# A change to a kernel

A Trainium2 kernel in raw Bass. Each change is traced through the code before it is run; then its result is given, and at the end why.

## The inputs

From the reference program:

~~~python
kernel_name = 'mk_lm_tower_d1_tok_ids1024_r4_c0cdb6'
~~~

The reference program's inputs, by name, type and shape:

~~~text
x: int32 [4, 1024]
L0_tok_coeff_weight: float32 [50257, 4]
L0_tok_base_embed_weight: float32 [4, 256]
L0_tok_lang_bias: float32 [4, 256]
L0_attn_Wv: float32 [256, 256]
L0_attn_bv: float32 [256]
L0_attn_Wo: float32 [256, 256]
L0_attn_bo: float32 [256]
L0_ffn_moe_router: float32 [256, 8]
L0_ffn_moe_w13: float32 [8, 256, 1024]
L0_ffn_moe_w2: float32 [8, 512, 256]
~~~

## The kernel

This version passes the check below. Parts that the changes do not touch are left out, as marked.

~~~python
from contextlib import ExitStack
import concourse.bass as bass
from concourse import mybir
F32 = mybir.dt.float32
BF16 = mybir.dt.bfloat16
F16 = mybir.dt.float16
I32 = mybir.dt.int32
U32 = mybir.dt.uint32
ALU = mybir.AluOpType
ACT = mybir.ActivationFunctionType
X = mybir.AxisListType.X
ds = bass.ds
P = 128
NBATCH, S, D = 4, 1024, 256
T = NBATCH * S
NT = T // P
# ... lines 17 to 21 left out
E, FF = 8, 512
# ... lines 23 to 28 left out
NJ = D // DK
NR = S // NJ
ETILES = 2 * T // P + E
ECOLS = ETILES + 2
# ... lines 33 to 38 stand in the diff
GITEMS = 4 * 2 * KT
GQUADS = GITEMS // 4
ITEMS = GROUPS * GITEMS
# ... lines 42 to 47 left out
        self.eng, self.sem, self.n = eng, sem, 0
# ... lines 49 to 57 left out
def weights_phase(nc, g, ins, sem, tmp):
    PS = g.PS
# ... lines 60 to 74 left out
    gathered, x_in = g.gathered, g.x_in
    BC, BCT, M5T, KMOV, MMASK, MREP = range(1, 7)
    paired, pairs_copied = sem("w_paired"), sem("w_pairs_copied")
    dve_out = sem("w_dve_out")
    with nc.Block() as block:
        @block.sync
        def _(sp):
            sp.dma_start(g.xi[:], ins["x_t"]).then_inc(x_in, 16)
            sp.dma_start(base_s[:], ins["bases"]).then_inc(small_in, 16)
            sp.dma_start(lb_s[:], ins["lbias"]).then_inc(small_in, 16)
            for n in range(NB):
                sp.dma_start(cst_s[n:n + 1, :], ins["lbias"][2:3, :]).then_inc(small_in, 16)
            sp.dma_start(bv_s[:], ins["bv_col"]).then_inc(small_in, 16)
            sp.dma_start(wvT_s[:], ins["wvT"].rearrange("(c p) e -> p c e", p=P)).then_inc(wv_in, 16)
            sp.dma_start(g.woT_s[:], ins["woT"].rearrange("(c p) e -> p c e", p=P)).then_inc(wo_in, 16)
            sp.wait_ge(const_ready, 1)
            sp.dma_start(g.resid[XC0 - 1:XC0, :], ins["bo"]).then_inc(ex_in, 16)
            sp.wait_ge(dve_out, BC)
            sp.dma_start(g.resid[XC0:XROWS, :], bt[:]).then_inc(ex_in, 16)
            sp.wait_ge(ex_in, 32)
        @block.gpsimd
        def _(pool):
            step = Chain(pool, pool_step)
            pool.wait_ge(x_in, 16)
            for t in range(NT):
                pool.indirect_dma_start(g.cw[:, t, :], None, ins["coeff"],
                                        bass.IndirectOffsetOnAxis(g.xi[:, t:t + 1].bitcast(U32), 0)).then_inc(gathered, 16)
                if t == 0:
                    step(pool.memset(g.ident[:], 0.0))
                    step(pool.affine_select(g.ident[:], g.ident[:], [[-1, P]], ALU.not_equal, 1.0, 0, 1))
                    step(pool.tensor_copy(g.identb[:], g.ident[:]))
                    step(pool.tensor_copy(g.identh[:], g.ident[:]))
                    step(pool.memset(head_mask[:], 1.0))
                    step(pool.affine_select(head_mask[:], head_mask[:], [[P, 2], [-DK, H]], ALU.is_ge, 0.0, 0, 1))
                    step(pool.affine_select(head_mask[:], head_mask[:], [[-P, 2], [DK, H]], ALU.is_ge, 0.0, DK - 1, -1))
                    step(pool.iota(mod_i[:], [[1, P]], P, -1))
                    step(pool.memset(g.resid[:], 0.0))
                    step(pool.memset(g.kr[:], 0.0))
                    ones_at = g.kr[0:H].rearrange("p (h r) -> p h r", h=H)[:, :, 0:NSPLIT * NA]
                    ones_at = ones_at.rearrange("p h (s n) -> p h s n", n=NA)[:, :, :, NB]
                    step(pool.affine_select(ones_at, ones_at, [[-1, H], [0, NSPLIT]], ALU.not_equal, 1.0, 0, 1))
                    pool.iota(g.iota_p[:], [[0, 1]], 0, 1).then_inc(const_ready, 1)
            pool.wait_ge(gathered, 16 * NT)
        @block.vector
        def _(dve):
            link = Chain(dve, dve_step)
            def give(instruction):
                instruction.then_inc(dve_out, 1)
# ... lines 123 to 133 left out
            dve.wait_ge(dve_out, BCT)
# ... lines 135 to 138 left out
            dve.wait_ge(dve_out, M5T)
# ... lines 140 to 179 left out
        def _(pe):
            pe.wait_ge(const_ready, 1)
            pe.wait_ge(dve_out, BC)
# ... lines 183 to 185 left out
            pe.wait_ge(dve_out, BCT)
# ... lines 187 to 198 left out
            pe.wait_ge(dve_out, KMOV)
# ... lines 200 to 206 left out
            pe.wait_ge(dve_out, MMASK)
# ... lines 208 to 211 left out
            pe.wait_ge(dve_out, MREP)
# ... lines 213 to 215 left out
        def _(act):
            copy_pairs(act, g, range(0, PAIRS_EARLY), 0, paired, pairs_copied)
# ... lines 218 to 226 left out
def copy_pairs(act, g, ks, bank, paired, copied):
    for i, k in enumerate(ks):
        act.wait_ge(paired, i + 1)
        act.copy(g.pair[:, k, :], g.PS[:, bank + i, :]).then_inc(copied, 1)
def tokens_phase(nc, g, sem, tmp):
    PS = g.PS
    tmax, csum, quad = tmp("tmax", [P, NT]), tmp("csum", [P, NT]), tmp("quad", [P, NT, NB, NB])
    var, t1, rstd = tmp("var", [P, NT]), tmp("t1", [P, NT]), tmp("rstd", [P, NT])
# ... lines 235 to 240 left out
    dve_step, dve_out, act_step, pe_step = sem("t_dve_step"), sem("t_dve_out"), sem("t_act_step"), sem("t_pe_step")
# ... lines 242 to 245 left out
    UT = NT // 8
# ... lines 247 to 249 left out
    with nc.Block() as block:
        @block.sync
        def _(sp):
            sp.wait_ge(xq_ready, 1)
            for b in range(NBATCH):
                sp.wait_ge(ak_copied[b % 2], b // 2 + 1)
                sp.dma_start(g.xq[0:32, S * b:S * b + S], g.ak[0:32, S * b:S * b + S]).then_inc(xq_in, 16)
            sp.wait_ge(xq_in, 16 * NBATCH)
        @block.vector
        def _(dve):
            link = Chain(dve, dve_step)
            def give(instruction):
                instruction.then_inc(dve_out, 1)
            link(dve.tensor_reduce(tmax[:], g.cw[:], X, ALU.max))
            give(dve.tensor_tensor(g.cw[:], g.cw[:], tmax[:].unsqueeze(2).to_broadcast([P, NT, NB]), ALU.subtract))
            def own_times_a(n):
                dve.wait_ge(u_mm, n + 1)
                tiles = slice(UT * n, UT * n + UT)
                dve.tensor_tensor(u_a[:, tiles], PS[:, 4 + n % 4, 0:UT * H * NA].rearrange("p (t h n) -> p t h n", t=UT, n=NA),
                                  g.xtok[:, tiles, XR0:XC0].unsqueeze(2).to_broadcast([P, UT, H, NA]), ALU.mult).then_inc(u_times_a, 1)
            dve.wait_ge(act_step, 1)
# ... lines 271 to 280 left out
            dve.wait_ge(act_step, 2)
# ... lines 282 to 285 left out
            dve.wait_ge(dve_out, XTOK)
# ... lines 287 to 303 left out
            for n in range(0, 4, 2):
                dve.wait_ge(ak_mm, n + 1)
                dve.tensor_copy(g.ak[:, S * n:S * n + S], PS[:, n, :].bitcast(BF16)).then_inc(ak_copied[0], 1)
# ... lines 307 to 314 left out
            dve.wait_ge(dve_out, GMAX)
# ... lines 316 to 328 left out
        def _(act):
            act.wait_ge(dve_out, SUBMAX)
            act.activation(g.cw[:], g.cw[:], ACT.Exp).then_inc(act_step, 1)
            act.activation(gall[0:1, 0:1], g.ident[0:1, 0:1], ACT.Sqrt)
            act.wait_ge(dve_out, VAR)
            act.activation(rstd[:], var[:], ACT.Sqrt).then_inc(act_step, 1)
            copy_pairs(act, g, range(PAIRS_EARLY, KT), 4, paired, pairs_copied)
            for n in range(1, 8, 2):
                act.wait_ge(xT_mm, n + 1)
                act.copy(g.xT[:, 512 * n:512 * n + 512], PS[0:XROWS, n, :]).then_inc(xT_copied[1], 1)
            for n in range(1, 4, 2):
                act.wait_ge(ak_mm, n + 1)
                act.copy(g.ak[:, S * n:S * n + S], PS[:, n, :].bitcast(BF16)).then_inc(ak_copied[1], 1)
        @block.gpsimd
        def _(pool):
            step = Chain(pool, pool_step)
            pool.memset(g.xq[:], 1.0).then_inc(xq_ready, 1)
            pool.memset(g.va[:], 0.0).then_inc(va_zeroed, 1)
            step(pool.memset(g.fold_sel[:], 0.0))
            picks = g.fold_sel[:].rearrange("p (c s r) -> p c s r", c=2, s=4)
# ... lines 349 to 354 stand in the diff
            pairs = g.iota_i[:, 0:2 * KT].rearrange("p (k t) -> p k t", k=2)
            step(pool.iota(pairs, [[1, 2], [2 * P, KT]], 1, 2))
            step(pool.tensor_copy(g.pair_no[:], pairs))
        @block.tensor
        def _(pe):
# ... lines 360 to 370 left out
            pe.wait_ge(dve_out, XTOK)
# ... lines 372 to 377 left out
            pe.wait_ge(dve_out, AKREP)
# ... lines 379 to 386 left out
            pe.wait_ge(dve_out, DMAX)
# ... lines 388 to 390 left out
            pe.wait_ge(dve_out, GMAX)
            pe.transpose(PS[0:1, 1, 0:H], gmax[:, 0:1], g.ident[0:H, 0:H]).then_inc(pe_step, 1)
def row_maxima_phase(nc, g, sem, tmp):
    PS = g.PS
# ... lines 395 to 397 left out
    zeroed, replicated, u_mm, u_copied = sem("rm_zeroed"), sem("rm_replicated"), sem("rm_u_mm"), sem("rm_u_copied")
    tile_in, scored, maxed, negated = sem("rm_tile_in"), sem("rm_scored"), sem("rm_maxed"), sem("rm_negated")
    turned, taken = sem("rm_turned"), sem("rm_taken")
    with nc.Block() as block:
        @block.sync
        def _(sp):
            needed = sp.value_load(g.flag[0:1, 0:1], min_val=0, max_val=1)
            with sp.If(needed > 0):
                sp.wait_ge(zeroed, 2)
                for k in range(4):
                    sp.dma_start(xTr[32 * k:32 * k + NA, :], g.xT[XR0:XC0, 0:T]).then_inc(replicated, 16)
                sp.wait_ge(replicated, 64)
        @block.vector
        def _(dve):
            needed = dve.value_load(g.flag[0:1, 0:1], min_val=0, max_val=1)
            with dve.If(needed > 0):
                dve.sem_inc(u_copied, FREE)
                dve.sem_inc(maxed, FREE)
                dve.memset(xTr[:], 0.0).then_inc(zeroed, 1)
                dve.memset(u_s[:], 0.0).then_inc(zeroed, 1)
                dve.wait_ge(zeroed, 2)
                with dve.Fori(0, NBATCH) as b:
                    with dve.Fori(0, KT) as q:
                        t = b * KT + q
                        dve.wait_ge(u_mm, t + FREE)
                        dve.tensor_copy(xtile[:, 0, :], g.xT[:, ds(t * P, P)]).then_inc(tile_in, 1)
                        dve.wait_ge(u_mm, t + 1 + FREE)
                        dve.wait_ge(scored, t * H + FREE)
# ... lines 426 to 429 left out
                        for h in range(H):
                            dve.wait_ge(scored, t * H + h + 1 + FREE)
                            m = 2 + 2 * (h % 2)
                            dve.tensor_reduce(rmax[:, ds(t, 1), h], PS[:, m:m + 2, :].rearrange("p b k -> p (b k)").unsqueeze(1), X, ALU.max).then_inc(maxed, 1)
                dve.wait_ge(maxed, NT * H + FREE)
# ... lines 435 to 449 left out
        def _(pe):
            needed = pe.value_load(g.flag[0:1, 0:1], min_val=0, max_val=1)
            with pe.If(needed > 0):
                pe.sem_inc(u_mm, FREE)
                pe.sem_inc(scored, FREE)
                pe.wait_ge(replicated, 64)
                with pe.Fori(0, NBATCH) as b:
                    with pe.Fori(0, KT) as q:
                        t = b * KT + q
                        pe.wait_ge(tile_in, t + 1)
                        pe.wait_ge(u_copied, t + FREE)
# ... lines 461 to 464 left out
                        pe.wait_ge(u_copied, t + 1 + FREE)
                        for h in range(H):
                            m = 2 + 2 * (h % 2)
                            pe.wait_ge(maxed, t * H + max(h - 1, 0) + FREE)
# ... lines 469 to 477 left out
def attention_phase(nc, g, sem, tmp):
    PS = g.PS
# ... lines 480 to 485 left out
    scores_ready, exp_done, summed = sem("scores_ready"), sem("exp_done"), sem("a_summed")
# ... lines 487 to 493 left out
    with nc.Block() as block:
        @block.tensor
        def _(pe):
# ... lines 497 to 516 left out
            def sums(quad):
                grp, kt, c, _ = place(4 * quad)
# ... lines 519 to 525 left out
                last.then_inc(summed, 1)
# ... lines 527 to 557 left out
        def _(pool):
            pool.memset(g.z_blk[:], 0.0)
        @block.scalar
        def _(act):
            for u in range(UNITS):
                act.wait_ge(scores_ready, u + 1)
                if u >= RING:
                    act.wait_ge(summed, (WIDE * (u - RING) + WIDE - 1) // 4 + 1)
                n, buf, at = len(unit_items(u)), WIDE * (u % BUFS), WIDE * (u % RING)
                act.activation(prob[:, at:at + n, :].rearrange("p n q -> p (n q)"),
                               PS[:, buf:buf + n, :].rearrange("p c q -> p (c q)"), ACT.Exp).then_inc(exp_done, 1)
        @block.vector
        def _(dve):
            def query_features(grp, half):
# ... lines 572 to 575 left out
                dve.scalar_tensor_tensor(ures[:], u1[:], g.part_c[:, 0:1], PS[:, UB, :], ALU.mult, ALU.add).then_inc(u_read, 1)
# ... lines 577 to 581 left out
                dve.scalar_tensor_tensor(qf[:, grp % 2, 512 * half:512 * half + 512], u2[:], g.part_c[:, 1:2], ures[:],
                                         ALU.mult, ALU.add).then_inc(qf_ready, 1)
                dve.wait_ge(qf_ready, n + 1)
            def fold_out(grp):
# ... lines 586 to 588 left out
                dve.reciprocal(rden[:], sums[:, :, :, NB]).then_inc(rden_step, 1)
# ... lines 590 to 598 left out
            for grp in range(GROUPS):
# ... lines 600 to 602 left out
                    query_features(grp + 1, 0)
                    query_features(grp + 1, 1)
                dve.wait_ge(summed, GQUADS * (grp + 1))
# ... lines 606 to 612 stand in the diff
    def copy_blocks(copy, eng, i):
        for b in range(NBATCH):
            eng.wait_ge(zT_mm, b + 1)
            for jp in range(2):
                r = NR * i + 32 * jp
                src = PS[32 * i:32 * i + 32, 2 * (b % 2):2 * (b % 2) + 2, :].rearrange("p c (k q r) -> p (c k) q r", k=4, q=2)
# ... lines 619 to 625 stand in the diff
                b, k = t // KT, t % KT
                if b >= 2 and k == 0:
                    pe.wait_ge(zT_copied[0], b - 1)
                    pe.wait_ge(zT_copied[1], b - 1)
                last = pe.transpose(PS[0:NR, 2 * (b % 2) + k // 4, P * (k % 4):P * (k % 4) + P],
                                    g.z[:, b, 2 * k:2 * k + 2].rearrange("p h j n -> p (h j n)"), g.ident[:])
                if k == KT - 1:
                    last.then_inc(zT_mm, 1)
            for t in range(NT):
                k, bank = t % KT, 4 + t % 4
                pe.wait_ge(zT_copied[0], t // KT + 1)
                pe.wait_ge(zT_copied[1], t // KT + 1)
                if t >= 4:
                    pe.wait_ge(h_copied, t - 3)
                pe.matmul(PS[:, bank, 0:D], g.xT[:, P * t:P * t + P], g.resid[:], start=True, stop=False)
                pe.matmul(PS[:, bank, 0:D], g.z_blk[:, t, :], g.pair[:, k, 0:D], start=False, stop=True).then_inc(h_mm, 1)
        @block.scalar
        def _(act):
            copy_blocks(act.copy, act, 0)
        @block.vector
        def _(dve):
            link = Chain(dve, dve_step)
            copy_blocks(dve.tensor_copy, dve, 1)
            for t in range(NT):
                dve.wait_ge(h_mm, t + 1)
                dve.tensor_tensor(g.h1[:, t, :], PS[:, 4 + t % 4, 0:D], g.pair[:, t % KT, D:2 * D], ALU.add).then_inc(h_copied, 1)
                if t >= 1:
                    dve.wait_ge(h_copied, t)
                    dve.bn_stats(stats[:, t - 1, :], g.h1[:, t - 1, :]).then_inc(h_stats, 1)
            dve.wait_ge(h_copied, NT)
            dve.bn_stats(stats[:, NT - 1, :], g.h1[:, NT - 1, :]).then_inc(h_stats, 1)
            dve.wait_ge(h_stats, NT)
            dve.tensor_tensor(g.mean[:], stats[:, :, 1], stats[:, :, 4], ALU.add)
            dve.tensor_tensor(g.var[:], stats[:, :, 2], stats[:, :, 5], ALU.add)
            link(dve.tensor_tensor(mean_d[:], stats[:, :, 1], stats[:, :, 4], ALU.subtract))
            dve.tensor_scalar(g.mean[:], g.mean[:], -0.5, None, ALU.mult)
            dve.tensor_scalar(g.var[:], g.var[:], 1.0 / D, None, ALU.mult)
            link(dve.tensor_tensor(mean_d[:], mean_d[:], mean_d[:], ALU.mult))
            link(dve.tensor_scalar(mean_d[:], mean_d[:], 0.25, EPS, ALU.mult, ALU.add))
            dve.tensor_tensor(g.var[:], g.var[:], mean_d[:], ALU.add)
def routing_phase(nc, g, router, w13, w2, sem, tmp):
    PS = g.PS
    XB, WB = 4, 4
    xn, x_parts, xnT = tmp("xn", [P, XB, D]), tmp("x_parts", [P, 2, XB, 2, D], F16), tmp("xnT", [P, 2, 2, P])
    w_raw = tmp("w_raw", [P, WB, 2 * FF])
    t1, rstd, rt_s = tmp("t1_2", [P, NT]), tmp("rstd2", [P, NT]), tmp("rt_s", [P, 2, E])
    logits, top, top_i = tmp("logits", [P, NT, E]), tmp("top", [P, NT, 8]), tmp("top_i", [P, NT, 8], U32)
# ... lines 673 to 675 left out
    tiles_i, tiles = tmp("tiles_i", [P, E], I32), tmp("tiles", [P, E])
    first, shift = [tmp(f"first{i}", [P, E]) for i in range(4)], tmp("shift", [P, E])
    pos, pos_i, pos_r, pos_j = (tmp("pos", [P, 2, NT]), tmp("pos_i", [P, 2, 2, NT], I32), tmp("pos_r", [P, 2, NT]),
# ... lines 679 to 684 stand in the diff
    w_in, w_hi, w_lo = [sem(f"w_in{k}") for k in range(WB)], sem("w_hi"), sem("w_lo")
# ... lines 686 to 692 stand in the diff
            pieces.append((w13[e, P * c:P * c + P, :], g.w13_p[:, 0, c, e, :], g.w13_p[:, 1, c, e, :], None))
        pieces.append((w2[e].rearrange("(c p) d -> p c d", p=P), g.w2_p[:, 0, :, e, :], g.w2_p[:, 1, :, e, :], 4))
# ... lines 695 to 697 left out
    with nc.Block() as block:
        @block.sync
        def _(sp):
            sp.dma_start(rt_s[:], router.rearrange("(c p) e -> p c e", p=P)).then_inc(rt_in, 16)
            loaded = 0
            for q in range(NT // XB + 1):
                last = min(len(pieces), WB + (XB * q) // 3 if q < NT // XB else len(pieces))
                for n in range(loaded, last):
                    if n >= WB:
                        sp.wait_ge(w_lo, n - WB + 1)
                    sp.dma_start(raw(n), pieces[n][0]).then_inc(w_in[n % WB], 16)
                loaded = last
# ... lines 710 to 719 stand in the diff
                pool.wait_ge(w_hi, n + 1)
                pool.tensor_tensor(pieces[n][2], raw(n), pieces[n][1], ALU.subtract).then_inc(w_lo, 1)
        @block.scalar
        def _(act):
            def weights(n):
                act.wait_ge(w_in[n % WB], 16 * (n // WB + 1))
                act.copy(pieces[n][1], raw(n)).then_inc(w_hi, 1)
            def turned_copy(t):
                act.wait_ge(xn_turned, t + 1)
                if t >= 2:
                    act.wait_ge(l_mm, t - 1)
                act.copy(xnT[:, t % 2].rearrange("p c q -> p (c q)"), PS[:, t % 2, 0:2 * P]).then_inc(xnT_copied, 1)
            act.activation(rstd[:], g.var[:], ACT.Sqrt).then_inc(act_step, 1)
            for t in range(NT):
                act.wait_ge(xn_ready, t + 1)
                q = t // XB
                if t % XB == 0 and q >= 2:
                    act.wait_ge(x_stored[q % 2], 16 * (q // 2))
                act.copy(x_parts[:, q % 2, t % XB, 0, :], xn[:, t % XB, :]).then_inc(hi_ready, 1)
                if t >= 1:
                    turned_copy(t - 1)
                if t % 3 == 2:
# ... lines 742 to 748 stand in the diff
        def _(pe):
            def logit(t):
# ... lines 751 to 765 left out
            pe.wait_ge(dve_out, ROWTOT)
            pe.matmul(PS[:, 0, 0:E], g.tri[:], tiles[:], start=True, stop=True)
            pe.matmul(PS[:, 1, 0:E], g.ones[:], tiles[:], start=True, stop=True).then_inc(pe_step, 1)
# ... lines 769 to 774 left out
        def _(dve):
            link = Chain(dve, dve_step)
            def give(instruction):
                instruction.then_inc(dve_out, 1)
            def low_part(t):
                dve.wait_ge(hi_ready, t + 1)
                parts = x_parts[:, t // XB % 2, t % XB]
                dve.tensor_tensor(parts[:, 1, :], xn[:, t % XB, :], parts[:, 0, :], ALU.subtract).then_inc(lo_ready, 1)
            dve.wait_ge(act_step, 1)
# ... lines 784 to 786 left out
            for t in range(NT):
                if t >= XB:
                    dve.wait_ge(xn_turned, t - XB + 1)
                    dve.wait_ge(lo_ready, t - XB + 1)
                dve.tensor_scalar(xn[:, t % XB, :], g.h1[:, t, :], rstd[:, t:t + 1], g.mean[:, t:t + 1],
                                  ALU.mult, ALU.add).then_inc(xn_ready, 1)
# ... lines 793 to 796 left out
            dve.wait_ge(l_mm, NT)
            link(dve.tensor_copy(logits[:].rearrange("p t e -> p (t e)"), PS[:, 3, 0:NT * E]))
# ... lines 799 to 805 stand in the diff
            link(dve.tensor_copy(top_f[:], top_i[:, :, 0:2].rearrange("p t k -> p k t")))
            for k in range(2):
# ... lines 808 to 810 left out
            link(dve.tensor_tensor(chosen[:], picked[:, 0].rearrange("p t e -> p e t"),
                                   picked[:, 1].rearrange("p t e -> p e t"), ALU.add))
            src, step = chosen, 1
            while step < NT:
                dst = count[(step.bit_length() - 1) % 2]
                dve.tensor_copy(dst[:, :, 0:step], src[:, :, 0:step])
                link(dve.tensor_tensor(dst[:, :, step:], src[:, :, step:], src[:, :, 0:NT - step], ALU.add))
                src, step = dst, 2 * step
# ... lines 819 to 827 stand in the diff
            link(dve.tensor_scalar(tiles_i[:], tiles_i[:], 7, None, ALU.logical_shift_right))
            link(dve.tensor_copy(tiles[:], tiles_i[:]))
            src = tiles
            for i, step in enumerate((1, 2, 4)):
                dve.tensor_copy(first[i][:, 0:step], src[:, 0:step])
                link(dve.tensor_tensor(first[i][:, step:], src[:, step:], src[:, 0:E - step], ALU.add))
                src = first[i]
            link(dve.tensor_tensor(first[3][:], src[:], tiles[:], ALU.subtract))
            link(dve.scalar_tensor_tensor(shift[:], first[3][:], float(P), PS[:, 0, 0:E], ALU.mult, ALU.add))
            link(dve.tensor_tensor(place[:], place[:], shift[:].unsqueeze(2).to_broadcast([P, E, NT]), ALU.add))
# ... lines 838 to 853 left out
            for e in range(1, E):
                link(dve.scalar_tensor_tensor(te_f[:, e % 2, :], g.iota_r[:, 0:ECOLS], first[3][:, e:e + 1],
                                              te_f[:, (e + 1) % 2, :], ALU.is_ge, ALU.add))
            link(dve.tensor_scalar(shift[0:1, 0:1], first[2][0:1, E - 1:E], float(USUAL), None, ALU.is_gt))
            dve.tensor_copy(g.more[:], shift[0:1, 0:1])
            link(dve.tensor_copy(g.tile_expert[:, 1:ECOLS + 1], te_f[0:1, (E - 1) % 2, :]))
            dve.tensor_copy(g.tile_expert[:, 0:1], g.tile_expert[:, 1:2])
            dve.wait_ge(hot_used, 2 * NT)
            slot = PS[:, 2, 0:NBATCH * ECOLS].rearrange("p (b j) -> p b j", b=NBATCH)
            for b in range(NBATCH):
                last = dve.tensor_scalar(filled[:, b, :], slot[:, b, :], 0.0, float(2 * S * b - 4 * T - 1), ALU.is_gt, ALU.mult)
            link(last)
# ... lines 866 to 884 stand in the diff
    def steps(eng, body, end):
        more = eng.value_load(g.more[0:1, 0:1], min_val=0, max_val=1)
# ... lines 887 to 894 left out
    with nc.Block() as block:
        @block.sync
        def _(sp):
            sp.sem_inc(y_free, FREE + 1)
            def relay(i):
                for k in range(2):
                    sp.wait_ge(y_out[k], i * 16 + 16)
                    sp.sem_inc(y_free, 1)
            def end(tiles):
                pass
            steps(sp, relay, end)
        @block.gpsimd
        def _(pool):
            def gather(j):
# ... lines 909 to 924 stand in the diff
                        scatter(j - 5)
            def end(tiles):
                for m in range(tiles - 3, tiles):
                    scatter(m)
                for k in range(2):
                    pool.wait_ge(y_out[k], 16 * (tiles // 2))
# ... lines 931 to 938 left out
        def _(pe):
            def turn_x(k, arrived, copied):
                pe.wait_ge(xs_in[k], arrived)
# ... lines 942 to 946 left out
            def up(k, e, copied, free):
                pe.wait_ge(x_copied, copied)
                pe.wait_ge(hid_ready, free)
# ... lines 950 to 956 left out
            def turn_hidden(k, ready, free):
                pe.wait_ge(hid_ready, ready)
                pe.wait_ge(hidT_ready, free)
# ... lines 960 to 965 left out
            def down(k, e, ready, free):
                pe.wait_ge(hidT_ready, ready)
                pe.wait_ge(y_copied, free)
# ... lines 969 to 977 left out
            pe.sem_inc(hid_turned, FREE)
            pe.sem_inc(y_mm, FREE)
            pe.wait_ge(zeroed, 2)
# ... lines 981 to 990 left out
            def end(tiles):
                down(1, expert(tiles), tiles + FREE, tiles - 1 + FREE)
            steps(pe, body, end)
        @block.scalar
        def _(act):
            def copy_x(k, turned, used):
                act.wait_ge(x_turned, turned)
                if used is not None:
                    act.wait_ge(up_mm, used)
                act.copy(xsT[:, k].rearrange("p c q -> p (c q)"), PS[:, XB, :].bitcast(F16)[:, 0:4 * P]).then_inc(x_copied, 1)
            def silu(k, up_done, free):
# ... lines 1002 to 1011 stand in the diff
            silu(0, 1, FREE)
            def body(i):
                for k in range(2):
# ... lines 1015 to 1023 stand in the diff
            def hidden(k, n, free):
                dve.wait_ge(silu_done, n + 1)
                dve.wait_ge(hid_turned, free)
                dve.tensor_tensor(hid[:], act_s[:, k, :], PS[:, up_bank(k) + 1, :], ALU.mult).then_inc(hid_step, 1)
                dve.wait_ge(hid_step, n * 2 + 1)
                dve.tensor_copy(hid_p[:, k, 0, :], hid[:]).then_inc(hid_step, 1)
                dve.wait_ge(hid_step, n * 2 + 2)
                dve.tensor_tensor(hid_p[:, k, 1, :], hid[:], hid_p[:, k, 0, :], ALU.subtract).then_inc(hid_ready, 1)
                dve.wait_ge(hid_ready, n + 1 + FREE)
            dve.memset(xs[:], 0.0).then_inc(zeroed, 1)
            dve.memset(hidT[:], 0.0).then_inc(zeroed, 1)
            dve.sem_inc(hid_ready, FREE)
            dve.sem_inc(hidT_ready, FREE)
            hidden(0, 0, FREE)
            def body(i):
                for k in range(2):
                    j = i * 2 + k
                    dve.wait_ge(hid_turned, j + 1 + FREE)
                    dve.wait_ge(y_mm, j + FREE)
                    dve.tensor_copy(hidT[:, k].rearrange("p c q -> p (c q)"), PS[:, HTB, :].bitcast(BF16)).then_inc(hidT_ready, 1)
                    hidden(1 - k, j + 1, j + FREE)
# ... lines 1045 to 1082 stand in the diff
            return whole.enter_context(nc.sbuf_tensor(name, shape, dt))
        def sem(name):
# ... lines 1085 to 1092 stand in the diff
        g.fold_sel = held("fold_sel", [P, 64])
        g.tri = held("tri", [P, P])
        g.ones = held("ones", [P, P])
        g.iota_i = held("iota_i", [P, P], I32)
        g.iota_r, g.iota_h = held("iota_r", [P, P]), held("iota_h", [P, P], F16)
        g.pair_no = held("pair_no", [P, 2, KT])
        g.iota_p = held("iota_p", [P, 1], I32)
# ... lines 1100 to 1110 stand in the diff
        g.h1 = held("h1", [P, NT, D])
        with ExitStack() as to_residual:
            def kept(name, shape, dt=F32):
                return to_residual.enter_context(nc.sbuf_tensor(name, shape, dt))
            g.pair, g.resid = kept("pair", [P, KT, 2 * D]), kept("resid", [XROWS, D])
            g.z, g.xT = kept("z", [P, NBATCH, H, NJ // 2, NB]), kept("xT", [XROWS, T])
            g.z_blk = kept("z_blk", [P, NT, P])
            with ExitStack() as attending:
# ... lines 1119 to 1126 left out
                g.ak = here("ak", [P, T], BF16)
                g.va = here("va", [P, NT, 2, PART])
                with ExitStack() as setting_up:
                    def early(name, shape):
                        return setting_up.enter_context(nc.sbuf_tensor(name, shape, F32))
                    g.woT_s, g.m_blk = early("woT_s", [P, 2, D]), early("m_blk", [P, 2, H, NJ, NB])
                    g.bias_wide = early("bias_wide", [P, H, NR])
                    phase(weights_phase, nc, g, ins)
# ... lines 1135 to 1145 stand in the diff
    from concourse import mybir as mb
    from concourse.bass_utils import run_bass_kernel_spmd as run
    given = {k: np.asarray(v) for k, v in inputs.items()}
    bv, bo = given["L0_attn_bv"], given["L0_attn_bo"]
    arrays = {
        "x_t": np.ascontiguousarray(given["x"].reshape(NT, P).T),
# ... lines 1152 to 1154 left out
        "wvT": np.ascontiguousarray(given["L0_attn_Wv"].T),
        "bv_col": np.ascontiguousarray(bv.reshape(2, P).T),
        "woT": np.ascontiguousarray(given["L0_attn_Wo"].T),
        "bo": np.ascontiguousarray(bo.reshape(1, D)),
        "router": np.ascontiguousarray(given["L0_ffn_moe_router"]),
        "w13": np.ascontiguousarray(given["L0_ffn_moe_w13"]),
        "w2": np.ascontiguousarray(given["L0_ffn_moe_w2"]),
    }
# ... lines 1163 to 1169 stand in the diff
~~~

## The check

Each version is built for the chip and then run in the instruction-level simulator with its race detector on. The run must end, and the outputs must be finite and agree with the reference within bounds. A version can fail by a data race, a semaphore race, a deadlock, NaN or inf, wrong values, a read of memory that it has not written, or a refusal by the build. The simulator fills memory that was never written with NaN and refuses most reads of bytes that still belong to an earlier tile.

## Change 1, to the kernel above

~~~diff
--- before.py
+++ after.py
@@ -33,6 +33,7 @@
 USUAL = ETILES - 4
 SAFE = 40.0
 PAIRS_EARLY = 5
+XW = 2 * D + 32
 FREE = 2
 WIDE, BUFS, RING = 3, 2, 5
 GROUPS = NBATCH * HG
@@ -349,6 +350,8 @@
             step(pool.affine_select(picks, picks, [[-8, 2], [-32, 4], [-1, 8]], ALU.not_equal, 1.0, 0, 1))
             step(pool.memset(g.ones[:], 1.0))
             step(pool.affine_select(g.tri[:], g.ones[:], [[1, P]], ALU.is_gt, 0.0, 0, -1))
+            step(pool.iota(g.spare_i[:], [[0, 1]], T, 1))
+            step(pool.tensor_copy(g.spare_row[:], g.spare_i[:]))
             step(pool.iota(g.iota_i[:], [[1, P]], 0, 0))
             step(pool.tensor_copy(g.iota_r[:], g.iota_i[:]))
             step(pool.tensor_copy(g.iota_h[:], g.iota_i[:]))
@@ -606,7 +609,7 @@
                 dve.tensor_copy(acc_s[:], PS[:, ACC, :]).then_inc(acc_copied, 1)
             fold_out(GROUPS - 1)
             dve.wait_ge(fold_read, GROUPS)
-def residual_phase(nc, g, sem, tmp):
+def residual_phase(nc, g, out, sem, tmp):
     PS = g.PS
     stats, mean_d = tmp("stats", [P, NT, 6]), tmp("mean_d", [P, NT])
     zT_mm, zT_copied = sem("zT_mm"), [sem("zT_copied_act"), sem("zT_copied_dve")]
@@ -619,7 +622,15 @@
                 last = copy(g.z_blk[r:r + 32, KT * b:KT * b + KT, NR * i:NR * i + NR], src[:, :, jp, :])
             last.then_inc(zT_copied[i], 1)
     h_mm, h_copied, h_stats, dve_step = sem("h_mm"), sem("h_copied"), sem("h_stats"), sem("h_dve_step")
+    STORE = 4
+    out_rows = out[0:T].rearrange("(t p) d -> p t d", p=P)
     with nc.Block() as block:
+        @block.sync
+        def _(sp):
+            for n in range(NT // STORE):
+                sp.wait_ge(h_copied, STORE * n + STORE)
+                sp.dma_start(out_rows[:, STORE * n:STORE * n + STORE],
+                             g.h1[:, STORE * n:STORE * n + STORE, :]).then_inc(g.h1_stored, 16)
         @block.tensor
         def _(pe):
             for t in range(NT):
@@ -679,6 +690,7 @@
                                 tmp("pos_j", [P, 2, NT]))
     HB = 8
     hot_r, hot_j = tmp("hot_r", [P, HB, P], F16), tmp("hot_j", [P, HB, ECOLS], F16)
+    idx = tmp("idx", [P, 2, ECOLS], I32)
     idx_f, filled, te_f = tmp("idx_f", [P, 2, ECOLS]), tmp("filled", [P, NBATCH, ECOLS]), tmp("te_f", [P, 2, ECOLS])
     xn_ready, hi_ready, lo_ready = sem("xn_ready"), sem("hi_ready"), sem("lo_ready")
     xn_turned, xnT_copied, l_mm, rt_in = sem("xn_turned"), sem("xnT_copied"), sem("l_mm"), sem("rt_in")
@@ -686,7 +698,8 @@
     x_stored = [sem("x_stored0"), sem("x_stored1")]
     dve_step, dve_out, act_step, pe_step = sem("r_dve_step"), sem("r_dve_out"), sem("r_act_step"), sem("r_pe_step")
     hot_ready, hot_used = sem("hot_ready"), sem("hot_used")
-    TOPDIFF, ROWTOT = range(1, 3)
+    wgt_stored = sem("wgt_stored")
+    TOPDIFF, ROWTOT, WEIGHTS = range(1, 4)
     pieces = []
     for e in range(E):
         for c in range(2):
@@ -710,10 +723,14 @@
                 if q < NT // XB:
                     sp.wait_ge(hi_ready, XB * q + XB)
                     sp.wait_ge(lo_ready, XB * q + XB)
-                    sp.dma_start(g.xrows.rearrange("(t p) d -> p t d", p=P)[:, XB * q:XB * q + XB],
+                    sp.dma_start(g.xrows.rearrange("(t p) d -> p t d", p=P)[:, XB * q:XB * q + XB, 0:2 * D],
                                  x_parts[:, q % 2].rearrange("p t c d -> p t (c d)")).then_inc(x_stored[q % 2], 16)
+            sp.wait_ge(dve_out, WEIGHTS)
+            sp.dma_start(g.xrows.rearrange("(t p) d -> p t d", p=P)[:, :, 2 * D:2 * D + 4].bitcast(F32),
+                         g.wgt[:]).then_inc(wgt_stored, 16)
             for k in range(2):
                 sp.wait_ge(x_stored[k], 16 * (NT // XB // 2))
+            sp.wait_ge(wgt_stored, 16)
         @block.gpsimd
         def _(pool):
             for n in range(len(pieces)):
@@ -742,7 +759,7 @@
                     weights(t // 3)
             turned_copy(NT - 1)
             act.wait_ge(dve_out, TOPDIFF)
-            act.activation(g.wgt[:, 1, :], g.wgt[:, 0, :], ACT.Exp).then_inc(act_step, 1)
+            act.activation(g.wgt[:, :, 1], g.wgt[:, :, 0], ACT.Exp).then_inc(act_step, 1)
             for n in range(NT // 3, len(pieces)):
                 weights(n)
         @block.tensor
@@ -799,7 +816,7 @@
             for t in range(NT):
                 last = dve.max(top[:, t, :], logits[:, t, :])
             link(last)
-            give(dve.tensor_tensor(g.wgt[:, 0, :], top[:, :, 1], top[:, :, 0], ALU.subtract))
+            give(dve.tensor_tensor(g.wgt[:, :, 0], top[:, :, 1], top[:, :, 0], ALU.subtract))
             for t in range(NT):
                 last = dve.max_index(top_i[:, t, :], top[:, t, :], logits[:, t, :])
             link(last)
@@ -819,9 +836,10 @@
             give(dve.tensor_copy(tiles[:], src[:, :, NT - 1]))
             dve.tensor_tensor(place[:], src[:], chosen[:], ALU.subtract)
             dve.wait_ge(act_step, 2)
-            link(dve.tensor_scalar(g.wgt[:, 0, :], g.wgt[:, 1, :], 1.0, None, ALU.add))
-            link(dve.reciprocal(g.wgt[:, 0, :], g.wgt[:, 0, :]))
-            dve.tensor_tensor(g.wgt[:, 1, :], g.wgt[:, 1, :], g.wgt[:, 0, :], ALU.mult)
+            link(dve.tensor_scalar(g.wgt[:, :, 0], g.wgt[:, :, 1], 1.0, None, ALU.add))
+            link(dve.reciprocal(g.wgt[:, :, 0], g.wgt[:, :, 0]))
+            link(dve.tensor_tensor(g.wgt[:, :, 1], g.wgt[:, :, 1], g.wgt[:, :, 0], ALU.mult))
+            give(dve.tensor_tensor(g.wgt[:, :, 1], g.wgt[:, :, 1], g.wgt[:, :, 0], ALU.subtract))
             dve.wait_ge(pe_step, 1)
             link(dve.tensor_scalar(shift[:], PS[:, 1, 0:E], float(P - 1), None, ALU.add))
             link(dve.tensor_copy(tiles_i[:], shift[:]))
@@ -866,19 +884,24 @@
             link(dve.tensor_tensor(filled[:], filled[:], slot, ALU.add))
             link(dve.reduce_sum(idx_f[:, 0, :], filled[:].rearrange("p b j -> p j b"), X))
             link(dve.tensor_scalar(idx_f[:, 0, :], idx_f[:, 0, :], float(4 * T), None, ALU.add))
-            link(dve.tensor_copy(g.idx[:], idx_f[:, 0, :]))
-            link(dve.tensor_scalar(g.idx_tok[:], g.idx[:], 1, None, ALU.logical_shift_right))
-def experts_phase(nc, g, sem, tmp):
+            link(dve.tensor_copy(idx[:, 0], idx_f[:, 0, :]))
+            dve.tensor_scalar(idx[:, 1], idx[:, 0], 1, None, ALU.bitwise_and)
+            link(dve.tensor_scalar(idx[:, 0], idx[:, 0], 1, None, ALU.logical_shift_right))
+            dve.tensor_copy(g.second[:], idx[:, 1])
+            link(dve.tensor_copy(idx_f[:, 0, :], idx[:, 0]))
+            link(dve.tensor_scalar(idx_f[:, 0, :], idx_f[:, 0, :], g.spare_row[:], None, ALU.min))
+            link(dve.tensor_copy(g.idx_tok[:], idx_f[:, 0, :]))
+def experts_phase(nc, g, out, sem, tmp):
     PS = g.PS
-    xs, xsT = tmp("xs", [P, 2, 2 * D], F16), tmp("xsT", [P, 2, 4, P], F16)
+    xs, xsT = tmp("xs", [P, 2, XW], F16), tmp("xsT", [P, 2, 4, P], F16)
     act_s, hid = tmp("act_s", [P, 2, FF]), tmp("hid", [P, FF])
     hid_p, hidT = tmp("hid_p", [P, 2, 2, FF], BF16), tmp("hidT", [P, 2, 8, P], BF16)
-    y_s = tmp("y_s", [P, 2, D])
+    y_s, weight = tmp("y_s", [P, 2, D]), tmp("weight", [P, ECOLS + 1])
     xs_in, y_out = [sem("xs_in0"), sem("xs_in1")], [sem("y_out0"), sem("y_out1")]
     zeroed, x_turned, x_copied, up_mm = sem("zeroed"), sem("x_turned"), sem("x_copied"), sem("up_mm")
     silu_done, hid_ready, hid_turned = sem("silu_done"), sem("hid_ready"), sem("hid_turned")
     hidT_ready, y_mm, y_copied, y_free = sem("hidT_ready"), sem("y_mm"), sem("y_copied"), sem("y_free")
-    hid_step = sem("hid_step")
+    hid_step, weighed = sem("hid_step"), sem("weighed")
     XB, HTB, YB = 0, 5, (6, 7)
     def up_bank(k):
         return 1 + 2 * k
@@ -909,16 +932,28 @@
                 pool.indirect_dma_start(xs[:, j % 2, :], None, g.xrows,
                                         bass.IndirectOffsetOnAxis(g.idx_tok[:, j:j + 1].bitcast(U32), 0),
                                         bounds_check=T - 1, oob_is_err=False).then_inc(xs_in[j % 2], 16)
+            def weigh(j):
+                pool.wait_ge(xs_in[j % 2], 16 * (j // 2 + 1))
+                pair = xs[:, j % 2, 2 * D:2 * D + 4].bitcast(F32)
+                pool.tensor_scalar(weight[:, j + 1:j + 2], g.second[:, j:j + 1], pair[:, 1:2], pair[:, 0:1],
+                                   ALU.mult, ALU.add).then_inc(weighed, 1)
+            pool.memset(weight[:, 0:1], 0.0).then_inc(weighed, 1)
             pool.wait_ge(zeroed, 1)
             gather(0)
             gather(1)
             def scatter(m):
                 pool.wait_ge(y_copied, m + 2 + FREE)
-                pool.indirect_dma_start(g.ypair, bass.IndirectOffsetOnAxis(g.idx[:, m:m + 1].bitcast(U32), 0),
-                                        y_s[:, m % 2, :], None,
-                                        bounds_check=2 * T - 1, oob_is_err=False).then_inc(y_out[m % 2], 16)
+                if m >= 1:
+                    pool.wait_ge(y_out[(m - 1) % 2], 16 * ((m - 1) // 2 + 1))
+                else:
+                    pool.wait_ge(g.h1_stored, 16 * g.h1_stores)
+                pool.indirect_dma_start(out, bass.IndirectOffsetOnAxis(g.idx_tok[:, m:m + 1].bitcast(U32), 0),
+                                        y_s[:, m % 2, :], None, bounds_check=T + P - 1, oob_is_err=True,
+                                        compute_op=ALU.add).then_inc(y_out[m % 2], 16)
             def ahead(first, last):
                 for j in range(first, last):
+                    weigh(j - 2)
+                    pool.wait_ge(weighed, j)
                     pool.wait_ge(x_turned, j - 1)
                     gather(j)
                     if j >= 5:
@@ -1002,10 +1037,12 @@
                 act.wait_ge(up_mm, up_done)
                 act.wait_ge(hid_ready, free)
                 act.activation(act_s[:, k, :], PS[:, up_bank(k), :], ACT.Silu).then_inc(silu_done, 1)
-            def copy_y(k, ready, free):
+            def copy_y(k, m, ready, free, known):
                 act.wait_ge(y_mm, ready)
                 act.wait_ge(y_free, free)
-                act.copy(y_s[:, k, :], PS[:, YB[k], 0:D]).then_inc(y_copied, 1)
+                act.wait_ge(weighed, known)
+                act.activation(y_s[:, k, :], PS[:, YB[k], 0:D], ACT.Copy,
+                               scale=weight[:, ds(m, 1) if not isinstance(m, int) else slice(m, m + 1)]).then_inc(y_copied, 1)
             act.sem_inc(y_copied, FREE)
             copy_x(0, 1, None)
             copy_x(1, 2, None)
@@ -1015,9 +1052,9 @@
                     j = i * 2 + k
                     silu(1 - k, j + 2, j + FREE)
                     copy_x(k, j + 3, j + 1)
-                    copy_y(1 - k, j + 1 + FREE, j - 2 + FREE + 1)
+                    copy_y(1 - k, j, j + 1 + FREE, j - 2 + FREE + 1, j + 1)
             def end(tiles):
-                copy_y(1, tiles + 1 + FREE, tiles - 2 + FREE + 1)
+                copy_y(1, tiles, tiles + 1 + FREE, tiles - 2 + FREE + 1, tiles + 1)
             steps(act, body, end)
         @block.vector
         def _(dve):
@@ -1045,38 +1082,6 @@
             def end(tiles):
                 pass
             steps(dve, body, end)
-def output_phase(nc, g, out, sem, tmp):
-    CH, RING = 4, 4
-    y = tmp("y_in", [P, RING, CH, 2, D])
-    y_in = [sem(f"y_in{k}") for k in range(RING)]
-    added, summed, stored = sem("added"), sem("summed"), sem("stored")
-    rows = g.ypair.rearrange("(t p k) d -> p t (k d)", p=P, k=2)
-    out_rows = out.rearrange("b (t p) d -> p (b t) d", p=P)
-    with nc.Block() as block:
-        @block.sync
-        def _(sp):
-            for n in range(NT // CH):
-                if n >= RING:
-                    sp.wait_ge(summed, n - RING + 1)
-                sp.dma_start(y[:, n % RING].rearrange("p t k d -> p t (k d)"), rows[:, CH * n:CH * n + CH]).then_inc(y_in[n % RING], 16)
-        @block.vector
-        def _(dve):
-            for n in range(NT // CH):
-                dve.wait_ge(y_in[n % RING], 16 * (n // RING + 1))
-                for k in range(2):
-                    if k:
-                        dve.wait_ge(added, n + 1)
-                    for i in range(CH):
-                        t = CH * n + i
-                        last = dve.scalar_tensor_tensor(g.h1[:, t, :], y[:, n % RING, i, k, :], g.wgt[:, k, t:t + 1],
-                                                        g.h1[:, t, :], ALU.mult, ALU.add)
-                    last.then_inc(summed if k else added, 1)
-        @block.scalar
-        def _(act):
-            for n in range(NT // CH):
-                act.wait_ge(summed, n + 1)
-                act.dma_start(out_rows[:, CH * n:CH * n + CH], g.h1[:, CH * n:CH * n + CH, :]).then_inc(stored, 16)
-            act.wait_ge(stored, 16 * (NT // CH))
 def tower(nc, ins, out):
     with ExitStack() as whole:
         def held(name, shape, dt=F32):
@@ -1085,8 +1090,7 @@
             return whole.enter_context(nc.semaphore(name))
         g = Parts()
         g.PS = whole.enter_context(nc.psum_tensor("PS", [P, 8, 512], F32))
-        g.xrows = nc.dram_tensor("xrows", (T, 2 * D), F16, kind="Internal").ap()
-        g.ypair = nc.dram_tensor("ypair", (2 * T, D), F32, kind="Internal").ap()
+        g.xrows = nc.dram_tensor("xrows", (T, XW), F16, kind="Internal").ap()
         g.ident = held("ident", [P, P])
         g.identb = held("identb", [P, P], BF16)
         g.identh = held("identh", [P, P], F16)
@@ -1100,11 +1104,12 @@
         g.part_r = held("part_r", [P, 1])
         g.part_c = held("part_c", [P, 2])
         g.flag, g.more = held("flag", [1, 1], I32), held("more", [1, 1], I32)
-        g.idx, g.idx_tok = held("idx", [P, ECOLS], I32), held("idx_tok", [P, ECOLS], I32)
+        g.idx_tok, g.second = held("idx_tok", [P, ECOLS], I32), held("second", [P, ECOLS])
+        g.spare_i, g.spare_row = held("spare_i", [P, 1], I32), held("spare_row", [P, 1])
         g.tile_expert = held("tile_expert", [1, ECOLS + 1], I32)
-        g.wgt, g.mean, g.var = held("wgt", [P, 2, NT]), held("mean", [P, NT]), held("var2", [P, NT])
+        g.wgt, g.mean, g.var = held("wgt", [P, NT, 2]), held("mean", [P, NT]), held("var2", [P, NT])
         g.iota_e = g.iota_r[:, 0:E]
-        g.x_in, g.gathered = sem("x_in"), sem("gathered")
+        g.x_in, g.gathered, g.h1_stored, g.h1_stores = sem("x_in"), sem("gathered"), sem("h1_stored"), NT // 4
         def phase(run, *args):
             with ExitStack() as own:
                 run(*args, sem, lambda name, shape, dt=F32: own.enter_context(nc.sbuf_tensor(name, shape, dt)))
@@ -1135,11 +1140,10 @@
                     phase(tokens_phase, nc, g)
                 phase(row_maxima_phase, nc, g)
                 phase(attention_phase, nc, g)
-            phase(residual_phase, nc, g)
+            phase(residual_phase, nc, g, out)
         g.w13_p, g.w2_p = held("w13_p", [P, 2, 2, E, 2 * FF], BF16), held("w2_p", [P, 2, 4, E, D], BF16)
         phase(routing_phase, nc, g, ins["router"], ins["w13"], ins["w2"])
-        phase(experts_phase, nc, g)
-        phase(output_phase, nc, g, out)
+        phase(experts_phase, nc, g, out)
 def kernel(**inputs):
     import numpy as np
     import concourse.bacc as bacc
@@ -1163,7 +1167,7 @@
     nc = bacc.Bacc("TRN2", target_bir_lowering=False, num_devices=1)
     ins = {name: nc.dram_tensor(name, a.shape, mb.dt.from_np(a.dtype), kind="ExternalInput").ap()
            for name, a in arrays.items()}
-    out = nc.dram_tensor("out", (NBATCH, S, D), F32, kind="ExternalOutput").ap()
+    out = nc.dram_tensor("out", (T + P, D), F32, kind="ExternalOutput").ap()
     tower(nc, ins, out)
     r = run(nc, [arrays], core_ids=[0])
-    return r.results[0]["out"]
+    return r.results[0]["out"][:T].reshape(NBATCH, S, D)
~~~

### Trace

1. Hunks in the diff's order.
- `XW = 2*D + 32` = 544 fp16, so an `xrows` row is 1088 bytes.
- Tokens: Pool writes `g.spare_i` and `g.spare_row`.
- Residual: takes `out`; SP stores `g.h1` in 8 DMAs on `g.h1_stored`.
- Routing: tmp `idx` [P,2,ECOLS], semaphore `wgt_stored`, value `WEIGHTS` = 3. Token stores narrow to columns 0:512; a new DMA puts `g.wgt` in columns 512:516. `g.wgt` becomes [P,NT,2]. The second weight is kept as a difference. `g.second` and `g.idx_tok` replace `g.idx`.
- Experts: `xs` widens; `weight`, `weighed` and `weigh` are new; the scatter adds into `out`; `copy_y` scales.
- `output_phase` and `ypair` go; `out` becomes (4224, 256), sliced on return.

2. Can a store of `g.h1` leave too early? SP waits `h_copied >= STORE*n + STORE`. For n=0 that is 4, for n=3 it is 16, for n=7 it is 32. Each add on DVE increments once and ScalarE/VectorE queues are FIFO, so count 4n+4 covers tiles 0 to 4n+3. The stores outlive the block, but `g.h1` is in `held`, and the only later writer, the output phase, is removed. The remaining printed access is the read in `xn`.

3. Are the adds into `out` ordered after the stores? `scatter(0)` waits `g.h1_stored` for 16*8 = 128, the full total of eight DMAs, so no partial fill can satisfy it. `scatter(m)` for m >= 1 waits `y_out[(m-1)%2]` for `16*((m-1)//2+1)`: m=1 gives y_out[0] at 16, m=2 gives y_out[1] at 16, m=67 gives y_out[0] at 16*34 = 544. Each is the exact full count. The Trainium skill's DMA page warns that an accumulate beside another write of the same bytes loses data, so this serial chain is needed, and it is complete.

4. Could one scatter name a row twice? A tile serves one expert, and a token's top two are different experts, so real rows are unique. An empty slot has index 4T = 16384; shifted it is 8192, and the min with `spare_row` = 4096+p gives one row per partition. The largest, 4223, meets `bounds_check=T + P - 1` = 4223. For the gather, 4096+p exceeds T-1 and is skipped.

5. Index arithmetic on DVE. `link(dve.tensor_copy(idx[:, 0], ...))` completes before the AND. The shift then overwrites `idx[:, 0]` behind the AND that reads it: FIFO order, with the later instruction starting after the pipe empties, holds this write after read. The shift's `link` also closes the AND before `tensor_copy(g.second[:], idx[:, 1])`. Each step on `idx_f` is linked. 16384 is exact in fp32. `spare_row` was written by Pool in the tokens block.

6. Weights. After Exp, `[:, :, 1]` = e. Then `[:, :, 0]` = 1/(1+e), `[:, :, 1]` = e/(1+e), linked, and finally w1-w0. `weigh` computes second*(w1-w0)+w0: w0 for 0, w1 for 1. The gives on `dve_out` are TOPDIFF 1, ROWTOT 2, and this one 3 = `WEIGHTS`. SP waits for it, stores [P,32,2] fp32 into the bitcast view, and ends on `wgt_stored` 16. Offset 512 and row step 544 are even fp16 counts, hence whole fp32 words. The columns are disjoint from those of the token stores.

7. Run `weighed`. The memset makes it 1, `weigh(0)` 2, `weigh(j-2)` j. In `ahead`, j=2: `weigh(0)` waits xs_in[0] at 16, then `pool.wait_ge(weighed, 2)`, then `gather(2)` overwrites slot 0; the wait closes read before overwrite. At j=10, `weigh(8)` waits xs_in[0] at 80 and reaches 10. Scatter reaches m=j-5 in `ahead` and the tail starts at tiles-3, so the last j is tiles+1; `weigh(tiles-1)` brings the total to tiles+1, which `end` asks of ACT.

8. Which column does ACT scale by? At j=0, `copy_y` handles the dummy tile -1 with column 0, memset to 0.0; `known` is 1. At j=7 it handles tile 6 with column 7, written by `weigh(6)`, which is increment 8 = j+1. The end reads column `tiles`. `weight` has ECOLS+1 columns. A [P,1] pointer scale on an ACTIVATE reading PSUM is a stated form; the register-held column is the one builder detail that no printed line settles.

9. Deadlock? Pool at j=10 issues gather 10, then `scatter(5)` waits y_copied 7+FREE, ACT's body 6. That body needs `copy_x` of turned 9, so gather 8, and `weighed` 7: both already issued. `y_free` for body 6 asks 4+FREE+1, scatters 0 to 3 complete, and these precede on Pool. No cycle. SP's wait on `WEIGHTS` follows all its loads and token stores.

10. Removed waits: those of the output phase. The final drain is `pool.wait_ge(y_out[k], 16 * (tiles // 2))` on both parities, after which every add has landed.

11. Is anything unwritten read? The gather moves full 544-column rows, while columns 516 to 543 of `xrows` are never written. In `xs` those columns meet no printed reader: `weigh` takes 512:516. The PE turn lines are left out; `xsT` holds four blocks of 128, that is 512 columns. The adds also read rows 4096 to 4223 of `out`, which nothing writes first; `r.results[0]["out"][:T]` drops those rows. Both accesses stay exposed if the check counts any DMA read of unwritten DRAM, or an accumulate onto its NaN fill. No compute operand or returned row depends on them in the printed lines.

12. Partitions skipped by a gather: `dve.memset(xs[:], 0.0)` covers all 544 columns, and `pool.wait_ge(zeroed, 1)` precedes the gathers, so an empty slot's weight is zero or an older finite value, landing in a spare row.

13. Space: `idx` adds 2*74*4 = 592 bytes and `weight` 300, both small; `y_in` and `ypair` disappear.

14. Weighing. Ordering, counts, indices and weights close. The riskiest ordering access is the accumulate into `out`, closed by `pool.wait_ge(g.h1_stored, 16 * g.h1_stores)` and the per-scatter `y_out` wait. The doubt left is the unwritten DRAM of step 11, a G or E if counted. A pass is the likelier forecast, with that reservation.

Verdict before the run: it passes the check (chance of passing: 60 in 100).

### Result

The version produced NaN or inf.

~~~text
NonfiniteError: xrows has 3592 nan elements, 5.158547794117647% of the runs that the gather moves
~~~

## Trying a fix

Step 11 found it: columns 516 to 543 give 128 * 28 = 3584 of the 3592, in 128 * 544 = 69632 elements. The other 8 are likely fp32 weight halves read as fp16 NaN. `XW` must end at 516, the gather use fp32, and `out`'s spare rows start finite.

~~~diff
--- before.py
+++ after.py
@@ -34,5 +34,5 @@
 SAFE = 40.0
 PAIRS_EARLY = 5
-XW = 2 * D + 32
+XW = 2 * D + 4
 FREE = 2
 WIDE, BUFS, RING = 3, 2, 5
@@ -628,4 +628,6 @@
         @block.sync
         def _(sp):
+            sp.wait_ge(h_copied, 1)
+            sp.dma_start(out[T:T + P], g.h1[:, 0, :]).then_inc(g.h1_stored, 16)
             for n in range(NT // STORE):
                 sp.wait_ge(h_copied, STORE * n + STORE)
@@ -724,8 +726,8 @@
                     sp.wait_ge(hi_ready, XB * q + XB)
                     sp.wait_ge(lo_ready, XB * q + XB)
-                    sp.dma_start(g.xrows.rearrange("(t p) d -> p t d", p=P)[:, XB * q:XB * q + XB, 0:2 * D],
+                    sp.dma_start(g.xrows.rearrange("(t p) d -> p t d", p=P)[:, XB * q:XB * q + XB, 0:D].bitcast(F16),
                                  x_parts[:, q % 2].rearrange("p t c d -> p t (c d)")).then_inc(x_stored[q % 2], 16)
             sp.wait_ge(dve_out, WEIGHTS)
-            sp.dma_start(g.xrows.rearrange("(t p) d -> p t d", p=P)[:, :, 2 * D:2 * D + 4].bitcast(F32),
+            sp.dma_start(g.xrows.rearrange("(t p) d -> p t d", p=P)[:, :, D:D + 2],
                          g.wgt[:]).then_inc(wgt_stored, 16)
             for k in range(2):
@@ -930,5 +932,5 @@
         def _(pool):
             def gather(j):
-                pool.indirect_dma_start(xs[:, j % 2, :], None, g.xrows,
+                pool.indirect_dma_start(xs[:, j % 2, :].bitcast(F32), None, g.xrows,
                                         bass.IndirectOffsetOnAxis(g.idx_tok[:, j:j + 1].bitcast(U32), 0),
                                         bounds_check=T - 1, oob_is_err=False).then_inc(xs_in[j % 2], 16)
@@ -1091,5 +1093,5 @@
         g = Parts()
         g.PS = whole.enter_context(nc.psum_tensor("PS", [P, 8, 512], F32))
-        g.xrows = nc.dram_tensor("xrows", (T, XW), F16, kind="Internal").ap()
+        g.xrows = nc.dram_tensor("xrows", (T, XW // 2), F32, kind="Internal").ap()
         g.ident = held("ident", [P, P])
         g.identb = held("identb", [P, P], BF16)
@@ -1110,5 +1112,5 @@
         g.wgt, g.mean, g.var = held("wgt", [P, NT, 2]), held("mean", [P, NT]), held("var2", [P, NT])
         g.iota_e = g.iota_r[:, 0:E]
-        g.x_in, g.gathered, g.h1_stored, g.h1_stores = sem("x_in"), sem("gathered"), sem("h1_stored"), NT // 4
+        g.x_in, g.gathered, g.h1_stored, g.h1_stores = sem("x_in"), sem("gathered"), sem("h1_stored"), NT // 4 + 1
         def phase(run, *args):
             with ExitStack() as own:
~~~

Every gathered word is now written: 256 fp32 words carry the fp16 parts and 2 the weights. A pair of finite fp16 values cannot form an fp32 NaN, so the check stays meaningful. `scatter(0)` waits for nine stores, 144, including the finite seed of the spare rows. The risks are the builder's handling of the bitcast views, the row of 1032 bytes, and a later fault in the accumulating scatter or the scaled copy. Chance of passing: 80 in 100.

The patched version passed the check.

The pass confirms that the gather no longer meets NaN as the check counts it; the patched version was not run on a chip. The patch cures the unwritten read and, for the weight words, only retypes bytes that were valid. No hunk ran alone, so the seed of `out` is not shown to be needed. "`XW` must end at 516" is too strong: a store that fills columns 516 to 543 would also write them. The 28 unused columns of the 32 added ones are given up; the four that carry the weights stay.

## Why change 1 failed

The rule has two halves. This gather reads whole rows, so under this check every column of `xrows` has to be written, whether or not a later line uses it. The check also reads the moved elements in the gather's dtype, so valid fp32 words can look like NaN when they are moved as F16. About one low half in 32 has an all-ones F16 exponent, and 128 rows of two weights have 256 low halves, which makes eight likely; the message does not name them.

Before the change the row was `2 * D` F16 columns, all filled by the token stores, and it held nothing but F16 data.

The message shows that NaN in moved F16 elements is refused. On a chip the same-dtype gather copies bytes. `weigh` takes columns 512 to 515, and the printed `xsT` holds four blocks of 128, so no printed use touches the pad: only the checker objects.

The trace in hindsight. Step 11 found the place: "columns 516 to 543 of `xrows` are never written". It then let the verdict rest on the absence of a later reader, although the gather itself reads whole rows and the check's text says unwritten memory is filled with NaN.

Step 6 tested the weight columns for alignment, "whole fp32 words", and for overlap with the token stores. It did not ask what the gather sees in them as F16: `.bitcast(F32)` appears at the store and in `weigh`, but not in the gather.

Step 5 rests a write after read on "the later instruction starting after the pipe empties". The Trainium skill's Vector engine page says a next instruction that is not held starts earlier, so that reason is not available; no run reported a fault there.

Step 11's second concern, adds onto unwritten rows 4096 to 4223 of `out`, stays open. The patched version fills those rows from `g.h1[:, 0, :]` first, and no printed run reached a verdict on the adds without that store. The returned slice `[:T]` drops those rows.

To carry over. When a change widens a scratch row or packs another dtype into it, compare every column the gather moves with the columns the stores fill. Then read the packed bytes in the gather's own dtype, because this checker tests moved elements for NaN whether or not anything uses them.
